# A change to a kernel

A Trainium2 kernel in Tile for eight cores. Each change is traced through the code before it is run; then its result is given, and at the end why.

## The inputs

From the reference program:

~~~python
kernel_name = 'mk_xattn_ffn_d1_seqx_r8_9e6e47'
~~~

The reference program's inputs, by name, type and shape, before any split over the cores:

~~~text
x: bfloat16 [16, 128, 256]
fside_S2_0: bfloat16 [128]
ctx_2048: bfloat16 [16, 128, 256]
L0_xattn_k: bfloat16 [16, 256]
L0_ffn_Wg: bfloat16 [16, 256]
L0_ffn_W1: bfloat16 [16, 176, 256]
L0_ffn_W3: bfloat16 [16, 176, 256]
L0_ffn_W2: bfloat16 [16, 256, 176]
L0_ffn_Ws1: bfloat16 [352, 256]
L0_ffn_Ws3: bfloat16 [352, 256]
L0_ffn_Ws2: bfloat16 [256, 352]
~~~

## The kernel

This version passes the check below.

~~~python
import concourse.bass as bass
from concourse import mybir
from concourse.libnrt import (
    PhysicalAddress,
    get_dma_mask_from_physical,
    logical_to_physical_core_id,
)
AX = ("core_a", "core_b", "hbm")
BF = mybir.dt.bfloat16
F32 = mybir.dt.float32
ALU = mybir.AluOpType
ACTF = mybir.ActivationFunctionType
X = mybir.AxisListType.X
GROUPS = [list(range(8))]
NK = 22
def input_shard_spec():
    return {
        "x": (None, AX, None),
        "ctx_2048": (None, AX, None),
        "fside_S2_0": (AX,),
        "L0_xattn_k": (AX, None),
    }
def kernel(tc, ins, outs):
    nc = tc.nc
    out = outs[0]
    V, S, G, PE, SP = nc.vector, nc.scalar, nc.gpsimd, nc.tensor, nc.sync
    x, ctx = ins["x"], ins["ctx_2048"]
    kpad = nc.dram_tensor("kpad", [512], BF)
    pid = SP.partition_id()
    with tc.sbuf_pool(name="w", bufs=1) as wp, tc.sbuf_pool(
        name="s", bufs=2
    ) as sp, tc.psum_pool(name="ps", bufs=1) as pp, tc.manual_schedule():
        HH = [1, 0]
        gm8 = wp.tile([128, 2, 8], F32, name="gm8")
        V.memset(gm8[:], -1.0)
        pre = wp.tile([128, 1], F32, name="pre")
        S.activation(pre[:], gm8[:, 0, 0:1], ACTF.Silu)
        dum = wp.tile([128, 512], BF, name="dum")
        V.memset(dum[:], 0.0)
        xt = wp.tile([128, 2, 256], BF, name="xt")
        ct = wp.tile([128, 2, 256], BF, name="ct")
        skip = wp.tile([128, 2], BF, name="skip")
        Hk = wp.tile([128, 2, 256], BF, name="Hk")
        def tok(src, o):
            h = HH[o]
            return src[:, 8 * h : 8 * h + 8, :].rearrange("b j d -> j b d")
        SP.dma_start(out=xt[:, 0, :], in_=tok(x, 0))
        S.dma_start(out=ct[:, 0, :], in_=tok(ctx, 0))
        SP.dma_start(out=xt[:, 1, :], in_=tok(x, 1))
        S.dma_start(out=ct[:, 1, :], in_=tok(ctx, 1))
        kin = ins["L0_xattn_k"][:, :]
        G.dma_start(
            out=kpad[:].rearrange("(r c) -> r c", r=2),
            in_=bass.AP(tensor=kin.tensor, offset=0, ap=[[0, 2], [1, 256]]),
        )
        G.dma_start(
            out=Hk[:, 0, :],
            in_=bass.AP(tensor=kin.tensor, offset=129, ap=[[1, 128], [1, 256]]),
        )
        Wg = wp.tile([16, 256], BF, name="Wg")
        WgT = wp.tile([128, 2, 16], BF, name="WgT")
        Ws1T = wp.tile([128, 2, 384], BF, name="Ws1T")
        Ws3T = wp.tile([128, 2, 384], BF, name="Ws3T")
        KP = [(0, 8), (8, 16), (16, 22)]
        W1T = [wp.tile([128, b - a, 2, 128], BF, name=f"W1T{a}") for a, b in KP]
        W3T = [wp.tile([128, b - a, 2, 128], BF, name=f"W3T{a}") for a, b in KP]
        W2n = wp.tile([128, 16, 2, 8, NK], BF, name="W2n")
        W2p = wp.tile([128, 2, 2, 11, 16, 8], BF, name="W2p")
        W2T = wp.tile([128, 2, 2, 11, 128], BF, name="W2T")
        Ws2n = wp.tile([128, 2, 384], BF, name="Ws2n")
        Ws2T = wp.tile([128, 2, 3, 128], BF, name="Ws2T")
        V.memset(Ws2n[:, :, 352:384], 0.0)
        V.memset(Ws1T[:, :, 352:384], 0.0)
        V.memset(Ws3T[:, :, 352:384], 0.0)
        w1 = ins["L0_ffn_W1"].rearrange("e (s k) d -> (e s) (k d)", k=NK)
        w3 = ins["L0_ffn_W3"].rearrange("e (s k) d -> (e s) (k d)", k=NK)
        fs = ins["fside_S2_0"][:]
        def w2n(e0, e1, eng=SP):
            eng.dma_start(
                out=W2n[:, e0:e1].rearrange("p e t s k -> p e (t s k)"),
                in_=ins["L0_ffn_W2"][e0:e1].rearrange("e (p t) i -> p e (t i)", t=2),
            )
        def skipap(o):
            return bass.AP(tensor=fs.tensor, offset=8 * HH[o], ap=[[1, 8], [0, 16], [1, 1]])
        with nc.allow_non_contiguous_dma(reason="128 skip values"):
            G.dma_start(out=skip[:, 0:1], in_=skipap(0))
        w2n(0, 4)
        SP.dma_start(
            out=Hk[:, 1, :],
            in_=bass.AP(tensor=kpad[:].tensor, offset=129, ap=[[1, 128], [1, 256]]),
        )
        w2n(4, 8)
        SP.dma_start_transpose(out=Ws1T[:, :, 0:352], in_=ins["L0_ffn_Ws1"][:, :])
        with nc.allow_non_contiguous_dma(reason="128 skip values"):
            SP.dma_start(out=skip[:, 1:2], in_=skipap(1))
        SP.dma_start(out=Wg[:], in_=ins["L0_ffn_Wg"][:, :])
        def ldx(W, w, q):
            a, b = KP[q]
            SP.dma_start_transpose(
                out=W[q][:].rearrange("p k c f -> p (k c) f"), in_=w[:, a * 256 : b * 256],
            )
        SP.dma_start_transpose(out=Ws3T[:, :, 0:352], in_=ins["L0_ffn_Ws3"][:, :])
        ldx(W1T, w1, 0)
        ldx(W3T, w3, 0)
        ldx(W1T, w1, 1)
        ldx(W3T, w3, 1)
        I = wp.tile([128, 128], BF, name="I")
        J = wp.tile([128, 128], BF, name="J")
        Mf = wp.tile([128, 16], F32, name="Mf")
        M = wp.tile([128, 2, 8, 16], BF, name="M")
        tie = wp.tile([128, 2, 16], F32, name="tie")
        mhalf = wp.tile([128, 2], F32, name="mhalf")
        G.memset(I[:], 0.0)
        G.affine_select(
            out=I[:], in_=I[:], pattern=[[-1, 128]], compare_op=ALU.not_equal,
            fill=1.0, base=0, channel_multiplier=1,
        )
        G.memset(J[:], 0.0)
        G.affine_select(
            out=J[:], in_=J[:], pattern=[[1, 128]], compare_op=ALU.not_equal,
            fill=1.0, base=-127, channel_multiplier=1,
        )
        G.memset(mhalf[:], -0.5)
        dps = pp.tile([128, 512], F32, name="dps", tag="tp")
        def spin(n, cols=512):
            for _ in range(n):
                PE.matmul(dps[:, 0:cols], lhsT=dum[:, 0:128], rhs=dum[:, 0:cols], start=True,
                          stop=True)
        T = wp.tile([128, 2, 256], BF, name="T")
        cT = wp.tile([128, 2, 2, 128], BF, name="cT")
        vT = wp.tile([128, 2, 2, 128], BF, name="vT")
        v = wp.tile([128, 2, 256], BF, name="v")
        Dr = wp.tile([128, 2, 128], BF, name="Dr")
        crT = wp.tile([128, 2, 2, 128], BF, name="crT")
        sk = wp.tile([128, 2], F32, name="sk")
        w = wp.tile([128, 2, 256], BF, name="wsk")
        ss = wp.tile([128, 2, 256], BF, name="ss")
        u = wp.tile([128, 2, 256], BF, name="u")
        kv = wp.tile([128, 2, 2, 8, 8, 16], BF, name="kv")
        P = wp.tile([128, 2, 2, 8, 8, 16], BF, name="P")
        xn = [pp.tile([128, 256], F32, name=f"xn{o}", tag=f"xn{o}") for o in range(2)]
        xs = wp.tile([128, 2, 256], F32, name="xs")
        hn = wp.tile([128, 2, 256], BF, name="hn")
        xnT = wp.tile([128, 2, 2, 128], BF, name="xnT")
        midb = pp.tile([128, 2, 256], F32, name="midb", tag="mid")
        turn = [0]
        def mid():
            turn[0] += 1
            return midb[:, turn[0] % 2, :]
        def tpt(tag="tp"):
            t = pp.tile([128, 2, 128], BF, name="tp" + tag, tag=tag, bufs=4 if tag == "au" else 1)
            return t[:]
        hkp = {}
        def hankmask(o):
            G.affine_select(
                out=Hk[:, o, 0:128], in_=Hk[:, o, 0:128], pattern=[[1, 128]],
                compare_op=ALU.is_ge, fill=0.0, base=-127, channel_multiplier=1,
            )
        def hankel(o):
            hkp[o] = mid()
            PE.matmul(hkp[o], lhsT=J[:], rhs=Hk[:, o, :], start=True, stop=True)
        def transp(dst, src, eng):
            tp = tpt("au")
            for c in range(2):
                PE.transpose(tp[:, c, :], src[:, c * 128 : (c + 1) * 128], I[:])
            if eng is S:
                S.copy(dst, tp)
            else:
                eng.tensor_copy(dst, tp)
        def norm(dst, src, mv, r):
            V.tensor_scalar(dst, src, mv[:, 0:1], r, op0=ALU.subtract, op1=ALU.mult)
        def mkkv(o, c, half=None, eng=V):
            n, lo = (8, 0) if half is None else (4, 4 * half)
            eng.tensor_tensor(
                kv[:, o, c, lo : lo + n],
                vT[:, o, c, lo * 16 : (lo + n) * 16].rearrange("p (i b) -> p i b", b=16)
                .unsqueeze(2).to_broadcast([128, n, 8, 16]),
                cT[:, o, c, :].rearrange("p (j b) -> p j b", b=16)
                .unsqueeze(1).to_broadcast([128, n, 8, 16]),
                op=ALU.mult,
            )
        def conv(o, lc, ih, tag="au"):
            y = pp.tile([128, 4, 8, 16], F32, name="y", tag=tag, bufs=4 if tag == "au" else 1)
            isl = slice(4 * ih, 4 * ih + 4)
            if lc == 0:
                PE.matmul(y[:], lhsT=T[:, o, 0:128], rhs=kv[:, o, 0, isl],
                          start=True, stop=True)
            else:
                PE.matmul(y[:], lhsT=T[:, o, 128:256], rhs=kv[:, o, 0, isl],
                          start=True, stop=False)
                PE.matmul(y[:], lhsT=T[:, o, 0:128], rhs=kv[:, o, 1, isl],
                          start=False, stop=True)
            return y
        def evac(y):
            yb = sp.tile([128, 4, 8, 16], BF, name="yb", bufs=3)
            S.copy(yb[:], y[:])
            return yb
        def mulx(o, lc, ih, yb):
            V.tensor_tensor(
                P[:, o, lc, 4 * ih : 4 * ih + 4],
                yb[:],
                crT[:, o, lc, 64 * ih : 64 * ih + 64]
                .rearrange("p (i b) -> p i b", b=16)
                .unsqueeze(2).to_broadcast([128, 4, 8, 16]),
                op=ALU.mult,
            )
        def xn0(o):
            PE.matmul(xn[o][:], lhsT=I[:], rhs=xt[:, o, :], start=True, stop=False,
                      skip_group_check=True)
        def summ(o, lc, stop, half=(4, 5, 6, 7, 0, 1, 2, 3)):
            for i in half:
                PE.matmul(
                    xn[o][:, lc * 128 : (lc + 1) * 128],
                    lhsT=P[:, o, lc, i].rearrange("p j b -> p (j b)"),
                    rhs=I[:], start=False, stop=(stop and i == half[-1]),
                    skip_group_check=True,
                )
        def skipsum(o):
            Sp = mid()
            PE.matmul(Sp, lhsT=M[:, o].rearrange("p j b -> p (j b)"), rhs=w[:, o, :],
                      start=True, stop=True)
            S.copy(ss[:, o, :], Sp)
        def mkU(o):
            V.tensor_tensor(u[:, o, :], ss[:, o, :], ct[:, o, :], op=ALU.mult)
        def addu(o, stop):
            PE.matmul(xn[o][:], lhsT=I[:], rhs=u[:, o, :], start=False, stop=stop,
                      skip_group_check=True)
        def w2perm(hf, t, eh):
            es = slice(8 * eh, 8 * eh + 8)
            G.tensor_copy(
                W2p[:, hf, t, :, es],
                W2n[:, es, t, :, 11 * hf : 11 * hf + 11].rearrange("p e s k -> p k e s"),
            )
        def w2load(hf):
            SP.dma_start_transpose(
                out=W2T[:, hf].rearrange("p t k q -> p (t k) q"),
                in_=W2p[:, hf].rearrange("p t k e s -> p (t k e s)"),
            )
        st = wp.tile([128, 2, 6], F32, name="st")
        mv = wp.tile([128, 2, 2], F32, name="mv")
        ve = wp.tile([128, 2], F32, name="ve")
        rr = wp.tile([128, 2], F32, name="rr")
        def ln1s(o):
            V.bn_stats(st[:, o, :], xt[:, o, :])
            V.bn_aggr(mv[:, o, :], st[:, o, :])
        def ln1v(o):
            V.tensor_scalar(v[:, o, :], xt[:, o, :], mv[:, o, 0:1], None, op0=ALU.subtract)
        def ln1e(o):
            V.tensor_scalar(ve[:, o : o + 1], mv[:, o, 1:2], 1e-5, None, op0=ALU.add)
        def rstd(o):
            G.tensor_tensor(rr[:, o : o + 1], ve[:, o : o + 1], mhalf[:, 0:1], op=ALU.pow)
        def skr(o):
            G.tensor_tensor(sk[:, o : o + 1], skip[:, o : o + 1], rr[:, o : o + 1], op=ALU.mult)
        def scaled(o):
            V.tensor_scalar(Dr[:, o, :], I[:], rr[:, o : o + 1], None, op0=ALU.mult)
        def crt(o):
            t = pp.tile([128, 2, 128], F32, name="crtp", tag="au", bufs=4)
            for c in range(2):
                PE.matmul(t[:, c, :], lhsT=ct[:, o, c * 128 : (c + 1) * 128], rhs=Dr[:, o, :],
                          start=True, stop=True)
            S.copy(crT[:, o], t[:])
        def skipmask(o):
            G.tensor_tensor(
                M[:, o], Mf[:].unsqueeze(1).to_broadcast([128, 8, 16]),
                sk[:, o : o + 1].unsqueeze(2).to_broadcast([128, 8, 16]), op=ALU.mult,
            )
        def skipw(o, eng=G):
            eng.tensor_tensor(w[:, o, :], v[:, o, :], ct[:, o, :], op=ALU.mult)
        spin(5)
        xn0(0)
        ln1s(0)
        ln1e(0)
        ln1v(0)
        transp(cT[:, 0], ct[:, 0, :], S)
        rstd(0)
        hankmask(0)
        transp(vT[:, 0], v[:, 0, :], S)
        spin(1, 256)
        hankel(0)
        S.copy(T[:, 0, :], hkp[0])
        V.tensor_reduce(
            out=Mf[:], in_=I[:].rearrange("p (j b) -> p b j", b=16), axis=X, op=ALU.add
        )
        ln1s(1)
        scaled(0)
        ln1v(1)
        crt(0)
        transp(cT[:, 1], ct[:, 1, :], S)
        transp(vT[:, 1], v[:, 1, :], S)
        skipw(0)
        skr(0)
        skipmask(0)
        mkkv(0, 0, 0)
        mkkv(0, 0, 1)
        ln1e(1)
        rstd(1)
        hankmask(1)
        y00 = conv(0, 0, 0)
        y01 = conv(0, 0, 1)
        mkkv(0, 1)
        b01 = evac(y01)
        y10 = conv(0, 1, 0)
        y11 = conv(0, 1, 1, "tp")
        b10 = evac(y10)
        skipsum(0)
        mkkv(1, 0, eng=G)
        skr(1)
        mulx(0, 0, 0, y00)
        xn0(1)
        mulx(0, 0, 1, b01)
        mulx(0, 1, 1, y11)
        mkU(0)
        mulx(0, 1, 0, b10)
        scaled(1)
        mkkv(1, 1, 0)
        skipmask(1)
        G.dma_start(
            out=Ws2n[:, :, 0:352],
            in_=ins["L0_ffn_Ws2"].rearrange("(p t) i -> p t i", t=2),
        )
        summ(0, 0, False)
        hankel(1)
        S.copy(T[:, 1, :], hkp[1])
        summ(0, 1, False, (4, 5, 6, 7))
        addu(0, False)
        summ(0, 1, True, (0, 1, 2, 3))
        wgp = tpt()[:, :, 0:16]
        for c in range(2):
            PE.transpose(wgp[:, c, :], Wg[:, c * 128 : (c + 1) * 128], I[0:16, 0:16])
        S.copy(WgT[:], wgp)
        crt(1)
        z00, z01 = conv(1, 0, 0), conv(1, 0, 1)
        c00 = evac(z00)
        c01 = evac(z01)
        st2 = wp.tile([128, 2, 6], F32, name="st2")
        mv2 = wp.tile([128, 2, 2], F32, name="mv2")
        ve2 = wp.tile([128, 2], F32, name="ve2")
        rr2 = wp.tile([128, 2], F32, name="rr2")
        def ln2a(o):
            V.bn_stats(st2[:, o, :], xn[o][:])
            V.bn_aggr(mv2[:, o, :], st2[:, o, :])
            V.tensor_scalar(ve2[:, o : o + 1], mv2[:, o, 1:2], 1e-5, None, op0=ALU.add)
            G.tensor_tensor(rr2[:, o : o + 1], ve2[:, o : o + 1], mhalf[:, 0:1], op=ALU.pow)
            V.tensor_scalar(hn[:, o, :], xn[o][:], mv2[:, o, 0:1], None, op0=ALU.subtract)
        Dg = wp.tile([128, 2, 128], BF, name="Dg")
        def ln2b(o):
            V.tensor_scalar(Dg[:, o, :], I[:], rr2[:, o : o + 1], None, op0=ALU.mult)
        def xnt(o):
            t = pp.tile([128, 2, 128], F32, name="xtp", tag="tp")
            tp = t[:]
            for c in range(2):
                PE.matmul(tp[:, c, :], lhsT=hn[:, o, c * 128 : (c + 1) * 128], rhs=Dg[:, o, :],
                          start=True, stop=True)
            S.copy(xnT[:, :, o, :], tp)
        ln2a(0)
        mkkv(1, 1, 1)
        z10 = conv(1, 1, 0)
        c10 = evac(z10)
        ln2b(0)
        skipw(1, V)
        xnt(0)
        z11 = conv(1, 1, 1)
        mulx(1, 0, 0, c00)
        mulx(1, 0, 1, c01)
        mulx(1, 1, 0, c10)
        mulx(1, 1, 1, z11)
        G.iota(tie[:], pattern=[[0, 2], [1, 16]], base=0, channel_multiplier=0,
               allow_small_or_imprecise_dtypes=True)
        G.tensor_scalar(tie[:], tie[:], -(2.0**-22), 1.0, op0=ALU.mult, op1=ALU.add)
        H = wp.tile([128, NK + 3, 256], BF, name="H")
        xr = xnT[:].rearrange("p c h t -> p c (h t)")
        def piece(k):
            for q, (a, b) in enumerate(KP):
                if a <= k < b:
                    return q, k - a
        def up(dst, wt, toks):
            for c in range(2):
                PE.matmul(dst, lhsT=wt(c), rhs=xr[:, c, toks], start=(c == 0), stop=(c == 1))
        def r_up(ps, W, kk, toks):
            for s in range(2):
                q, kl = piece(2 * kk + s)
                up(ps[:, s, toks], lambda c: W[q][:, kl, c, :], toks)
        A, B, AB = slice(0, 128), slice(128, 256), slice(0, 256)
        def au(nm):
            return pp.tile([128, 2, 256], F32, name=nm, tag="au", bufs=4)
        def quarter(nm):
            t = au(nm)
            return t[:].rearrange("p a (b t) -> p (a b) t", b=2)
        def sh_half(toks, between=None):
            r = []
            for W in (Ws1T, Ws3T):
                if r and between:
                    between()
                ps = quarter("sh")
                for s in range(3):
                    up(ps[:, s, :], lambda c: W[:, c, 128 * s : 128 * s + 128], toks)
                r.append(ps[:, 0:3, :])
            return r
        def q_one(W, k0, toks, ps=None):
            if ps is None:
                ps = quarter("q")
            for s in range(4):
                q, kl = piece(k0 + s)
                up(ps[:, s, :], lambda c: W[q][:, kl, c, :], toks)
            return ps
        def q_half(k0, toks):
            return [q_one(W, k0, toks) for W in (W1T, W3T)]
        lg = mid()[:, 0:32].rearrange("p (o f) -> p o f", o=2)
        def logits(o):
            for c in range(2):
                PE.matmul(lg[:, o, :], lhsT=xnT[:, c, o, :], rhs=WgT[:, c, :],
                          start=(c == 0), stop=(c == 1))
        def silu_h(a, n):
            g = sp.tile([128, 4, 128], BF, name="gh", bufs=4)
            S.activation(g[:, 0:n, :], a, ACTF.Silu)
            return g[:, 0:n, :]
        def evac_h(b, n):
            bb = sp.tile([128, 4, 128], BF, name="bh", bufs=4)
            S.copy(bb[:, 0:n, :], b)
            return bb[:, 0:n, :]
        def mul_h(k0, n, toks, b, g):
            V.tensor_tensor(H[:, k0 : k0 + n, toks], b, g, op=ALU.mult)
        def act_half(ps, k0, n, toks, ev):
            a, b = ps
            g = silu_h(a, n)
            if ev:
                b = evac_h(b, n)
            return lambda: mul_h(k0, n, toks, b, g)
        pA = sh_half(A, lambda: skipsum(1))
        mkU(1)
        hA = act_half(pA, NK, 3, A, True)
        summ(1, 0, False)
        w2perm(0, 0, 0)
        w2n(8, 16, G)
        w2perm(0, 1, 0)
        ldx(W1T, w1, 2)
        ldx(W3T, w3, 2)
        SP.dma_start_transpose(
            out=Ws2T[:].rearrange("p t k q -> p (t k) q"),
            in_=Ws2n[:].rearrange("p t i -> p (t i)"),
        )
        summ(1, 1, False)
        addu(1, True)
        ln2a(1)
        hA()
        pA = q_half(0, A)
        logits(0)
        S.copy(xs[:, 0, :], xn[0][:])
        qA = act_half(pA, 0, 4, A, True)
        ln2b(1)
        pA = q_half(4, A)
        xnt(1)
        rA = act_half(pA, 4, 4, A, True)
        a8 = pp.tile([128, 4, 128], F32, name="a8", tag="xn0")
        q_one(W1T, 8, A, a8)
        logits(1)
        pB = sh_half(B)
        mx = wp.tile([128, 2], F32, name="mx")
        zz = wp.tile([128, 2, 16], F32, name="zz")
        e = wp.tile([128, 2, 16], F32, name="e")
        sm = wp.tile([128, 2], F32, name="sm")
        rs = wp.tile([128, 2], F32, name="rs")
        pn = wp.tile([128, 2, 16], F32, name="pn")
        mk = wp.tile([128, 2, 16], F32, name="mk")
        g8 = wp.tile([128, 2, 8], F32, name="g8")
        t8 = wp.tile([128, 2, 8], F32, name="t8")
        cw = wp.tile([128, 2, 16, 8], BF, name="cw")
        th = wp.tile([128, 2, 16], F32, name="th")
        den = wp.tile([128, 2, 16], F32, name="den")
        cb = wp.tile([128, 256], BF, name="cb")
        qA()
        V.tensor_reduce(out=mx[:], in_=lg, axis=X, op=ALU.max)
        V.tensor_tensor(zz[:], lg, mx[:].unsqueeze(2).to_broadcast([128, 2, 16]),
                        op=ALU.subtract)
        def bc4(t):
            return t.unsqueeze(2).to_broadcast([128, 2, 16])
        def gate1():
            V.tensor_scalar(den[:], th[:], -1.0, 1.0, op0=ALU.mult, op1=ALU.add)
        def gate2():
            V.reciprocal(den[:], den[:])
        def gate3():
            V.scalar_tensor_tensor(e[:], th[:], 1.0, den[:], op0=ALU.add, op1=ALU.mult)
            V.tensor_tensor(pn[:], e[:], tie[:], op=ALU.mult)
            V.tensor_reduce(out=sm[:], in_=e[:], axis=X, op=ALU.add)
        def gate4():
            V.tensor_reduce(
                out=gm8[:, :, 0:4], in_=pn[:].rearrange("p o (g s) -> p o g s", s=4),
                axis=X, op=ALU.max,
            )
            V.reciprocal(rs[:], sm[:])
            for o in range(2):
                V.max(out=g8[:, o, :], in_=gm8[:, o, :])
            V.tensor_tensor(pn[:], pn[:], bc4(rs[:]), op=ALU.mult)
        def gate5():
            for o in range(2):
                V.scalar_tensor_tensor(
                    mk[:, o].rearrange("p (g s) -> p g s", s=4),
                    gm8[:, o, 0:4].unsqueeze(2).to_broadcast([128, 4, 4]),
                    g8[:, o, 1:2],
                    pn[:, o].rearrange("p (g s) -> p g s", s=4),
                    op0=ALU.is_ge, op1=ALU.mult,
                )
            for o in range(2):
                V.max(out=t8[:, o, :], in_=mk[:, o])
        def gate6():
            for o in range(2):
                mb = mk[:, o].unsqueeze(2).to_broadcast([128, 16, 8])
                V.scalar_tensor_tensor(cw[:, o], mb, t8[:, o, 3:4], mb,
                                       op0=ALU.is_ge, op1=ALU.mult)
        def combine():
            cbp = mid()
            for o in range(2):
                PE.matmul(cbp[:, 128 * o : 128 * o + 128],
                          lhsT=cw[:, o].rearrange("p e s -> p (e s)"), rhs=I[:],
                          start=True, stop=True)
            S.copy(cb[:], cbp)
        S.activation(th[:], zz[:], ACTF.Tanh, scale=0.5)
        hB = act_half(pB, NK, 3, B, False)
        g8A = silu_h(a8[:], 4)
        qB = q_half(0, B)
        rA()
        hB()
        gate1()
        gate2()
        hB = act_half(qB, 0, 4, B, True)
        gate3()
        gate4()
        pB = q_half(4, B)
        hB()
        gate5()
        hB = act_half(pB, 4, 4, B, True)
        b8 = q_one(W3T, 8, A)
        b8e = evac_h(b8, 4)
        gate6()
        pB = q_half(8, B)
        hB()
        mul_h(8, 4, A, b8e, g8A)
        hB = act_half(pB, 8, 4, B, True)
        hB()
        for hf, t, eh in ((1, 0, 0), (1, 1, 0), (0, 0, 1), (0, 1, 1), (1, 0, 1), (1, 1, 1)):
            w2perm(hf, t, eh)
            if t and eh:
                w2load(hf)
        def weigh(kk, eng=V):
            hp = H[:, 2 * kk : 2 * kk + 2, :]
            eng.tensor_tensor(hp, hp, cb[:].unsqueeze(1).to_broadcast([128, 2, 256]),
                            op=ALU.mult)
        for kk in range(6, NK // 2):
            a = au("a")
            r_up(a, W1T, kk, AB)
            b = au("b")
            r_up(b, W3T, kk, AB)
            if kk == 6:
                combine()
            g = sp.tile([128, 2, 256], BF, name="g", bufs=3)
            S.activation(g[:], a[:], ACTF.Silu)
            if kk < 10:
                bb = sp.tile([128, 2, 256], BF, name="bb", bufs=3)
                S.copy(bb[:], b[:])
                b = bb
            V.tensor_tensor(H[:, 2 * kk : 2 * kk + 2, :], b[:], g[:], op=ALU.mult)
            if kk == 6:
                for p in range(3):
                    weigh(p, G)
            if kk == 10:
                S.copy(xs[:, 1, :], xn[1][:])
            for p in {6: (3,), 7: (4,), 8: (5, 6), 9: (7,), 10: (8,)}.get(kk, ()):
                weigh(p)
        for p in range(9, NK // 2):
            weigh(p)
        op_ = [pp.tile([128, 256], F32, name=f"op{o}", tag=f"xn{o}") for o in range(2)]
        ot = wp.tile([128, 2, 256], BF, name="ot")
        PARTS = [(0, (0, 8)), (1, (0, 3)), (1, (3, 7)), (1, (7, 8))]
        gath = [wp.tile([128, 8, 256], BF, name=f"gath{i}") for i in range(len(PARTS))]
        def down(k, w2sel, o, first, last):
            PE.matmul(
                op_[o][:], lhsT=H[:, k, o * 128 : (o + 1) * 128],
                rhs=w2sel, start=first, stop=last,
            )
        def shared_down(o):
            for s in range(3):
                down(NK + s, Ws2T[:, :, s], o, s == 0, False)
        def half(hf, o, ks):
            for k in ks:
                down(11 * hf + k, W2T[:, hf, :, k], o, False, hf == 1 and k == 10)
        def finish(o):
            V.tensor_tensor(
                ot[:, o, :].rearrange("p (q t) -> p q t", t=2),
                op_[o][:].rearrange("p (t q) -> p q t", t=2),
                xs[:, o, :].rearrange("p (q t) -> p q t", t=2),
                op=ALU.add,
            )
        shared_down(0)
        half(0, 0, (0, 1, 6, 7, 8, 9, 10, 2, 3, 4, 5))
        shared_down(1)
        half(0, 1, (0, 1, 6, 7, 8))
        half(1, 0, range(11))
        finish(0)
        half(0, 1, (9, 10, 2, 3, 4, 5))
        half(1, 1, range(11))
        finish(1)
        pidS = S.partition_id()
        done = wp.tile([128, 2], BF, name="done")
        G.tensor_copy(done[:], W2T[:, 1, :, 10, 0])
        with tc.collective(
            replica_groups=GROUPS, shared_outs=[t[:] for t in gath] + [done[:]], sems=len(PARTS),
        ) as cc:
            for o in range(2):
                h = HH[o]
                mine = [i for i, (po, _) in enumerate(PARTS) if po == o]
                for arm in tc.SwitchCoreId([mybir.EngineType.Pool], n=256):
                    r = arm.logical % 8
                    base = arm.logical - r
                    p0 = logical_to_physical_core_id(base, arm.node_id_4)
                    pa = PhysicalAddress.from_phys(p0, node_id=arm.node_id_4)
                    mask = get_dma_mask_from_physical(arm.pa.phys, p0)
                    if r == 0:
                        for i in mine:
                            lo, hi = PARTS[i][1]
                            tot = 0
                            for q in range(max(lo, 1), hi):
                                ph = logical_to_physical_core_id(base + q, arm.node_id_4)
                                tot += bin(get_dma_mask_from_physical(ph, p0)).count("1")
                            cc.wait_entry_barrier(synchronizes=[gath[i][:]])
                            cc.wait_inc(cc.sems[i], tot, acquire=[gath[i][:]])
                        continue
                    i = [i for i in mine if PARTS[i][1][0] <= r < PARTS[i][1][1]][0]
                    cc.remote_dma_fused([
                        bass.RemoteDMATransfer(
                            pieces=[
                                (
                                    [bass.Src(ot[16 * jj : 16 * jj + 16, o, :])],
                                    [bass.Dst(gath[i][16 * r : 16 * r + 16, jj, :],
                                              rid=pa.rid, pnc=pa.pnc,
                                              write_sem=cc.sems[i].sem)],
                                )
                                for jj in range(8)
                            ],
                            dma_engine_mask=mask,
                        )
                    ])
                ov = out.rearrange("b (r h j) d -> h r b j d", r=8, h=2)[h]
                S.dma_start(
                    out=ov[0].rearrange("b j d -> j b d"), in_=ot[:, o, :],
                    cond=(pidS == 0),
                )
                for i in mine:
                    lo, hi = max(PARTS[i][1][0], 1), PARTS[i][1][1]
                    eng, pe = (S, pidS) if i == 2 else (SP, pid)
                    eng.dma_start(
                        out=ov[lo:hi].rearrange("r b j d -> r b (j d)"),
                        in_=gath[i][16 * lo : 16 * hi].rearrange("p j d -> p (j d)"),
                        cond=(pe == 0),
                    )
~~~

## The check

Each version is built for the chip and then run in the instruction-level simulator with its race detector on. The run must end, and the outputs must be finite and agree with the reference within bounds. A version can fail by a data race, a semaphore race, a deadlock, NaN or inf, wrong values, a read of memory that it has not written, or a refusal by the build. The simulator fills memory that was never written with NaN and refuses most reads of bytes that still belong to an earlier tile. Tile gives a tile its slot at its first write; tiles of one tag take their slots in the order in which the code first writes them, while other ready work may be reordered; a deadlock over slots is found when the kernel is built.

## Change 1, to the kernel above

~~~diff
--- before.py
+++ after.py
@@ -109,7 +109,6 @@
         Mf = wp.tile([128, 16], F32, name="Mf")
         M = wp.tile([128, 2, 8, 16], BF, name="M")
         tie = wp.tile([128, 2, 16], F32, name="tie")
-        mhalf = wp.tile([128, 2], F32, name="mhalf")
         G.memset(I[:], 0.0)
         G.affine_select(
             out=I[:], in_=I[:], pattern=[[-1, 128]], compare_op=ALU.not_equal,
@@ -120,7 +119,6 @@
             out=J[:], in_=J[:], pattern=[[1, 128]], compare_op=ALU.not_equal,
             fill=1.0, base=-127, channel_multiplier=1,
         )
-        G.memset(mhalf[:], -0.5)
         dps = pp.tile([128, 512], F32, name="dps", tag="tp")
         def spin(n, cols=512):
             for _ in range(n):
@@ -238,17 +236,15 @@
             )
         st = wp.tile([128, 2, 6], F32, name="st")
         mv = wp.tile([128, 2, 2], F32, name="mv")
-        ve = wp.tile([128, 2], F32, name="ve")
         rr = wp.tile([128, 2], F32, name="rr")
         def ln1s(o):
             V.bn_stats(st[:, o, :], xt[:, o, :])
             V.bn_aggr(mv[:, o, :], st[:, o, :])
         def ln1v(o):
             V.tensor_scalar(v[:, o, :], xt[:, o, :], mv[:, o, 0:1], None, op0=ALU.subtract)
-        def ln1e(o):
-            V.tensor_scalar(ve[:, o : o + 1], mv[:, o, 1:2], 1e-5, None, op0=ALU.add)
         def rstd(o):
-            G.tensor_tensor(rr[:, o : o + 1], ve[:, o : o + 1], mhalf[:, 0:1], op=ALU.pow)
+            G.tensor_scalar(rr[:, o : o + 1], mv[:, o, 1:2], 1e-5, -0.5,
+                            op0=ALU.add, op1=ALU.pow)
         def skr(o):
             G.tensor_tensor(sk[:, o : o + 1], skip[:, o : o + 1], rr[:, o : o + 1], op=ALU.mult)
         def scaled(o):
@@ -269,7 +265,6 @@
         spin(5)
         xn0(0)
         ln1s(0)
-        ln1e(0)
         ln1v(0)
         transp(cT[:, 0], ct[:, 0, :], S)
         rstd(0)
@@ -292,7 +287,6 @@
         skipmask(0)
         mkkv(0, 0, 0)
         mkkv(0, 0, 1)
-        ln1e(1)
         rstd(1)
         hankmask(1)
         y00 = conv(0, 0, 0)
@@ -314,10 +308,6 @@
         scaled(1)
         mkkv(1, 1, 0)
         skipmask(1)
-        G.dma_start(
-            out=Ws2n[:, :, 0:352],
-            in_=ins["L0_ffn_Ws2"].rearrange("(p t) i -> p t i", t=2),
-        )
         summ(0, 0, False)
         hankel(1)
         S.copy(T[:, 1, :], hkp[1])
@@ -334,13 +324,12 @@
         c01 = evac(z01)
         st2 = wp.tile([128, 2, 6], F32, name="st2")
         mv2 = wp.tile([128, 2, 2], F32, name="mv2")
-        ve2 = wp.tile([128, 2], F32, name="ve2")
         rr2 = wp.tile([128, 2], F32, name="rr2")
         def ln2a(o):
             V.bn_stats(st2[:, o, :], xn[o][:])
             V.bn_aggr(mv2[:, o, :], st2[:, o, :])
-            V.tensor_scalar(ve2[:, o : o + 1], mv2[:, o, 1:2], 1e-5, None, op0=ALU.add)
-            G.tensor_tensor(rr2[:, o : o + 1], ve2[:, o : o + 1], mhalf[:, 0:1], op=ALU.pow)
+            G.tensor_scalar(rr2[:, o : o + 1], mv2[:, o, 1:2], 1e-5, -0.5,
+                            op0=ALU.add, op1=ALU.pow)
             V.tensor_scalar(hn[:, o, :], xn[o][:], mv2[:, o, 0:1], None, op0=ALU.subtract)
         Dg = wp.tile([128, 2, 128], BF, name="Dg")
         def ln2b(o):
@@ -353,6 +342,10 @@
                           start=True, stop=True)
             S.copy(xnT[:, :, o, :], tp)
         ln2a(0)
+        G.dma_start(
+            out=Ws2n[:, :, 0:352],
+            in_=ins["L0_ffn_Ws2"].rearrange("(p t) i -> p t i", t=2),
+        )
         mkkv(1, 1, 1)
         z10 = conv(1, 1, 0)
         c10 = evac(z10)
@@ -364,9 +357,6 @@
         mulx(1, 0, 1, c01)
         mulx(1, 1, 0, c10)
         mulx(1, 1, 1, z11)
-        G.iota(tie[:], pattern=[[0, 2], [1, 16]], base=0, channel_multiplier=0,
-               allow_small_or_imprecise_dtypes=True)
-        G.tensor_scalar(tie[:], tie[:], -(2.0**-22), 1.0, op0=ALU.mult, op1=ALU.add)
         H = wp.tile([128, NK + 3, 256], BF, name="H")
         xr = xnT[:].rearrange("p c h t -> p c (h t)")
         def piece(k):
@@ -442,6 +432,9 @@
         summ(1, 1, False)
         addu(1, True)
         ln2a(1)
+        G.iota(tie[:], pattern=[[0, 2], [1, 16]], base=0, channel_multiplier=0,
+               allow_small_or_imprecise_dtypes=True)
+        G.tensor_scalar(tie[:], tie[:], -(2.0**-22), 1.0, op0=ALU.mult, op1=ALU.add)
         hA()
         pA = q_half(0, A)
         logits(0)
@@ -640,15 +633,23 @@
                         )
                     ])
                 ov = out.rearrange("b (r h j) d -> h r b j d", r=8, h=2)[h]
-                S.dma_start(
-                    out=ov[0].rearrange("b j d -> j b d"), in_=ot[:, o, :],
-                    cond=(pidS == 0),
-                )
-                for i in mine:
+                def store(i, eng, me):
                     lo, hi = max(PARTS[i][1][0], 1), PARTS[i][1][1]
-                    eng, pe = (S, pidS) if i == 2 else (SP, pid)
                     eng.dma_start(
                         out=ov[lo:hi].rearrange("r b j d -> r b (j d)"),
                         in_=gath[i][16 * lo : 16 * hi].rearrange("p j d -> p (j d)"),
-                        cond=(pe == 0),
+                        cond=(me == 0),
                     )
+                def own():
+                    S.dma_start(
+                        out=ov[0].rearrange("b j d -> j b d"), in_=ot[:, o, :],
+                        cond=(pidS == 0),
+                    )
+                if o == 0:
+                    own()
+                    store(0, SP, pid)
+                else:
+                    store(1, SP, pid)
+                    store(3, SP, pid)
+                    own()
+                    store(2, S, pidS)
~~~

### Trace

1. The diff, hunk by hunk.
 - `mhalf` ([128, 2] F32) and its `G.memset` go.
 - `ve` and `ln1e` go. `rstd` becomes one `G.tensor_scalar` on `mv[:, o, 1:2]` with immediates 1e-5 and -0.5, writing `rr`.
 - The calls `ln1e(0)` and `ln1e(1)` go.
 - The `G.dma_start` into `Ws2n[:, :, 0:352]` moves from after `skipmask(1)` to after `ln2a(0)`.
 - `ve2` goes, and `ln2a` uses the same `G.tensor_scalar` form on `mv2`, writing `rr2`.
 - The `G.iota` and `G.tensor_scalar` on `tie` move from after `mulx(1, 1, 1, z11)` to after `ln2a(1)`.
 - The final stores are rewritten as `store` and `own`, with a new trace order for `o == 1`. No PSUM tile, tag or `bufs` value changes.

2. Removed names. Is `mhalf`, `ve`, `ve2` or `ln1e` still read anywhere? `mhalf` was read in `rstd` and `ln2a` only, and both are rewritten. `ve` was read only in `rstd`, and `ve2` only in `ln2a`. Both `ln1e` calls are deleted. No leftover reference exists, and SBUF use shrinks by a few bytes per partition.

3. Arithmetic of the new operation. The old path was V: `ve = var + 1e-5`, then G: `ve ** mhalf` with `mhalf` = -0.5. The new one is `op0=ALU.add` with 1e-5, then `op1=ALU.pow` with -0.5, giving (var + 1e-5)^-0.5. Argument order matches the positional form used for `tie[:], tie[:], -(2.0**-22), 1.0`, which is also a G two-operation instruction with two immediates. `mv[..., 1:2]` is the variance, the column that the old `ln1e` read. Variance is nonnegative, so the base is at least about 1e-5 and the power is finite.

4. Legality. Does the operand touch PSUM, which GpSimd cannot reach? `mv`, `mv2`, `rr` and `rr2` all come from `wp`, the SBUF pool; in `ln2a` only V reads `xn[o]` in PSUM. All are F32 [128, 1] slices at 4-byte multiples. `ALU.pow` on GpSimd was already issued through `tensor_tensor`; the Trainium skill does not say whether `tensor_scalar` there accepts pow as its second operation. That leaves a small open question of a refusal, with nothing printed that points to one.

5. Ordering of `mv`. V writes `mv[:, 0, :]` in `ln1s(0)`; G reads column 1 in `rstd(0)`, a cross-engine read after write on a tracked tile, for which Tile issues the wait. V later writes `mv[:, 1, :]` in `ln1s(1)`, which is disjoint bytes (offset 8 to 16 of each partition). `ln1v` only reads `mv`. `rstd(1)` follows `ln1s(1)` in the code. `rr` is then read by `scaled` (V) and `skr` (G) after `rstd`, for o = 0 and o = 1 alike. In `skr`, each core reads its own 16 partitions that it wrote itself, so the core-skew hazard does not arise.

6. Ordering of `mv2`. In `ln2a(o)` V does `bn_stats`, `bn_aggr`; G reads `mv2[:, o, 1:2]`; V reads `mv2[:, o, 0:1]` for `hn`. These two readers of `mv2` need no order between them. Each half of `mv2` is written once. `rr2` is read in `ln2b(o)` on V, after `ln2a(o)` for both values of o. Closed by Tile's tracking of `rr2`.

7. `Ws2n` DMA. Who writes before the reader? V's `memset` of columns 352 to 384 is far earlier and disjoint from 0 to 352. The reader is `SP.dma_start_transpose(out=Ws2T...)`, after `summ(1, 0, False)`, `w2n(8, 16, G)` and two `ldx`. The new place after `ln2a(0)` still precedes it, so the dependency is recorded write first. The transpose is still on SP, as is every DMA transpose in the kernel, so a second transposing stream does not appear.

8. Could the moved DMA stall in a cycle? On G it now sits behind `rr2` for o = 0, which waits for V's `bn_aggr` on `xn[0]`. That needs `summ(0, ...)` and `addu(0, False)` on PE, which need `P`, `u` and `kv`. The G work in that chain (such as `rstd(0)`, `hankmask(0)`, `skipw(0)`, `skr(0)`, `skipmask(0)`) precedes it in the G queue. `mkkv(1, 0, eng=G)` and `skipmask(1)` do too. Nothing in the chain reads `Ws2n`, so no cycle forms; SP merely waits later.

9. `tie` move. The first reader is `gate3`, `V.tensor_tensor(pn[:], e[:], tie[:], ...)`, after `hB = act_half(qB, ...)`, well below the new write. G's order is now `w2perm(0, 0, 0)`, the W2n DMA, `w2perm(0, 1, 0)`, `rr2` for o = 1, iota, scale. Does G wait on something that waits for `tie`? `w2perm(0, *, 0)` reads `W2n[:, 0:8]`, loaded by SP's first two `w2n` calls; `rr2` waits for `xn[1]`, fed by `summ(1, ...)`, `addu(1, True)` and `mkU(1)`. None uses `gate3`. The iota-to-scale pair works on the same partitions in each core.

10. Stores for o = 0. `mine` = [0]. Old: S own store, SP store of part 0 with lo, hi = 1, 8. New: `own()`, `store(0, SP, pid)`. Identical on both queues.

11. Stores for o = 1. `mine` = [1, 2, 3]. Old S stream: own, part 2; old SP stream: part 1, part 3. New trace: SP 1, SP 3, S own, S 2. Per queue nothing changes. Ranges: part 1 gives lo, hi = 1, 3; part 2 gives 3, 7; part 3 gives 7, 8; own covers r = 0. They are disjoint and cover all eight. `o` and `ov` are read inside the closures when called in the same trip, so they hold the right values. `i` from the arm's list expression is not used by `store`, which takes its own parameter.

12. Does a store read `gath[i]` before arrival? Each arm with r == 0 still runs `cc.wait_inc(cc.sems[i], tot, acquire=[gath[i][:]])` before the stores are traced, and the store reads `gath[i]`, the acquired tile. The conditions remain `pid == 0` on SP and `pidS == 0` on S, each from its own engine's register. Semaphore counts and `tot` are untouched.

13. Weighing. Every moved write still precedes its reader on tracked tiles, no queue cycle forms, and the values are the same formula. The riskiest new access is G's fused add-and-pow on `mv2`; its data side is closed by V's `bn_aggr` just above it, leaving only builder acceptance of pow in that form. The forecast is a pass.

Verdict before the run: it passes the check (chance of passing: 88 in 100).

### Result

The version was refused by the build.

~~~text
AssertionError: tensor_scalar on nc.gpsimd: op0=add and op1=pow must each be one of bypass, add, subtract, mult, max, min, is_equal, is_gt, is_ge, is_le, is_lt, the Pool engine's TENSOR_SCALAR op set (neuron-cc: NCC_IXCG966 "Instruction engine check failed (Pool)"; a bit-vector op pair is a Vector-engine-only form there, NCC_IBIR766). not_equal and the bit-vector ops run on nc.vector.tensor_scalar; divide, pow, mod and abs_max on neither engine's tensor_scalar
~~~

## Trying a fix

The message refuses a `tensor_scalar` on `nc.gpsimd` with `op0=add` and `op1=pow`: both must be in the Pool set it lists, which holds add and mult but not pow. Change 1 wrote that pair in `rstd` and again in `ln2a`; step 4 left pow in this form open. The message also bars pow from the Vector engine's `tensor_scalar`, so another engine would not help. The passing kernel raised to -0.5 through `G.tensor_tensor` with `mhalf`. A repair must supply that tensor exponent and a separate add. Restoring `ve`, `ve2` and `ln1e` would put the adds back on V. Adding on G into `rr` and `rr2`, then raising in place, keeps them off V. The add takes the mult-then-add form already used for `tie`. Both places are mended.

~~~diff
--- before.py
+++ after.py
@@ -120,4 +120,6 @@
             fill=1.0, base=-127, channel_multiplier=1,
         )
+        mhalf = wp.tile([128, 2], F32, name="mhalf")
+        G.memset(mhalf[:], -0.5)
         dps = pp.tile([128, 512], F32, name="dps", tag="tp")
         def spin(n, cols=512):
@@ -244,6 +246,7 @@
             V.tensor_scalar(v[:, o, :], xt[:, o, :], mv[:, o, 0:1], None, op0=ALU.subtract)
         def rstd(o):
-            G.tensor_scalar(rr[:, o : o + 1], mv[:, o, 1:2], 1e-5, -0.5,
-                            op0=ALU.add, op1=ALU.pow)
+            G.tensor_scalar(rr[:, o : o + 1], mv[:, o, 1:2], 1.0, 1e-5,
+                            op0=ALU.mult, op1=ALU.add)
+            G.tensor_tensor(rr[:, o : o + 1], rr[:, o : o + 1], mhalf[:, 0:1], op=ALU.pow)
         def skr(o):
             G.tensor_tensor(sk[:, o : o + 1], skip[:, o : o + 1], rr[:, o : o + 1], op=ALU.mult)
@@ -329,6 +332,7 @@
             V.bn_stats(st2[:, o, :], xn[o][:])
             V.bn_aggr(mv2[:, o, :], st2[:, o, :])
-            G.tensor_scalar(rr2[:, o : o + 1], mv2[:, o, 1:2], 1e-5, -0.5,
-                            op0=ALU.add, op1=ALU.pow)
+            G.tensor_scalar(rr2[:, o : o + 1], mv2[:, o, 1:2], 1.0, 1e-5,
+                            op0=ALU.mult, op1=ALU.add)
+            G.tensor_tensor(rr2[:, o : o + 1], rr2[:, o : o + 1], mhalf[:, 0:1], op=ALU.pow)
             V.tensor_scalar(hn[:, o, :], xn[o][:], mv2[:, o, 0:1], None, op0=ALU.subtract)
         Dg = wp.tile([128, 2, 128], BF, name="Dg")
~~~

Both refused pairs become mult and add, which the message lists, and pow returns to the `tensor_tensor` form that the passing kernel used. Multiplying by 1.0 is exact, so the values match. `mhalf` holds 8 bytes of data per partition. The in-place step stays on the same partitions, and V's readers come after it. The refusal could have hidden a fault in the moved DMA or the stores, but their order holds on reading. A pass is expected. Chance of passing: 91 in 100.

The patched version passed the check.

The run confirms that the build accepts both mended places and that the check passes; the patched version was not run on a chip. The patch cures the fault. It gives up the single fused instruction for two on G and brings back `mhalf`, while the epsilon add stays off V. Two sentences before the patch are too strong, "so another engine would not help" and "must supply that tensor exponent": the message bars pow only from `tensor_scalar` on Pool and Vector, and a `Sqrt` activation with `V.reciprocal` would be another route, untested here.

## Why change 1 failed

What decides is the operation set that an engine accepts for one kind of instruction, and here only the message prints that set. An operation that the engine takes between two tensors may be refused with an immediate. Before the change, the power took its exponent from a tile, a form that the build accepts, and the epsilon add was a separate `tensor_scalar` on V.

On a chip. The build refuses this version, so no program exists and nothing reaches a chip.

The trace in hindsight. Step 4 went wrong. It met the right question, then called it "a small open question of a refusal, with nothing printed that points to one", and step 13 still forecast a pass. The `tie` line that step 3 cites for the argument order uses `op0=ALU.mult, op1=ALU.add`, so it could not settle step 4's question about `pow`.

A hint was printed. The passing kernel fills a whole tile with -0.5 and adds epsilon on V, so that `pow` can run as `tensor_tensor`, while it uses immediates freely elsewhere. That detour suggests that the short form was unavailable. It does not prove it: the list of operations stands only in the message.

Step 6 has the readers of `mv2` right. The findings of steps 7 to 12 on the moved DMA, `tie` and the stores agree with the patched version, which keeps those hunks and passed.

To carry over. When a change moves an ALU operation to another kind of instruction or to another engine, as in folding a `tensor_tensor` with a constant tile into a `tensor_scalar`, check each ALU operation against that instruction's own list on that engine: here `pow` built as `tensor_tensor` on Pool and was refused in `tensor_scalar`.
